# A change to a kernel

A Trainium2 kernel in Tile. Each change is traced through the code before it is run; then its result is given, and at the end why.

## The inputs

The reference program's inputs, by name, type and shape:

~~~text
x: float32 [6250, 256]
src: int32 [100000]
dst: int32 [100000]
edge_weight: float32 [100000]
L0_gnn_W: float32 [256, 256]
L0_gnn_b: float32 [256]
L0_mix_Wq: float32 [256, 256]
L0_mix_Wkv: float32 [512, 256]
L0_mix_Wproj: float32 [256, 256]
L0_mix_bproj: float32 [256]
L0_ffn_router_w: float32 [32, 256]
L0_ffn_router_b: float32 [32]
L0_ffn_W1: float32 [32, 256, 64]
L0_ffn_b1: float32 [32, 64]
L0_ffn_W2: float32 [32, 64, 256]
L0_ffn_b2: float32 [32, 256]
L1_gnn_W: float32 [256, 256]
L1_gnn_a_l: float32 [1, 4, 64]
L1_gnn_a_r: float32 [1, 4, 64]
L1_mix_kln_weight: float32 [8, 1, 32]
L1_mix_kln_bias: float32 [8, 1, 32]
L1_mix_vln_weight: float32 [8, 1, 32]
L1_mix_vln_bias: float32 [8, 1, 32]
L1_ffn_gate_w: float32 [256, 16]
L1_ffn_gate_b: float32 [16]
L1_ffn_w1: float32 [16, 256, 512]
L1_ffn_b1: float32 [16, 512]
L1_ffn_w2: float32 [16, 512, 256]
L1_ffn_b2: float32 [16, 256]
L1_ffn_gamma: float32 [256]
L1_ffn_beta: float32 [256]
~~~

## The kernel

This version passes the check below. Parts that the changes do not touch are left out, as marked.

~~~python
from contextlib import ExitStack
import concourse.bass as bass
import concourse.tile as tile
from concourse import mybir
from concourse.bass import ds
from concourse._compat import with_exitstack
F32 = mybir.dt.float32
I32 = mybir.dt.int32
U32 = mybir.dt.uint32
AF = mybir.ActivationFunctionType
OP = mybir.AluOpType
AX = mybir.AxisListType
PSUM = bass.MemoryType.PSUM
# ... lines 14 to 17 left out
P = 128
N = 6250
# ... lines 20 to 25 left out
GS = 256
NG = (E + NT * (GS - 1)) // GS
ES = NG * GS // P
# ... lines 29 to 34 left out
SC = 1024
LB = 13
GT = 32
B = P // 32
# ... lines 39 to 45 left out
def gps_kernel(ctx, tc, x, src, dst, edge_weight, g0_W, g0_b, m0_WqT, m0_WkvT, m0_WpT, m0_bp,
# ... lines 47 to 59 left out
    before = cst.tile([P, P], F32, name="before")
    nc.vector.tensor_scalar(before, iota, pcol, None, op0=OP.is_gt)
# ... lines 62 to 241 left out
        nc.vector.tensor_scalar(nt, nt, float(P), None, op0=OP.mult)
# ... lines 243 to 390 left out
        held = logits(0)
        for j, t0 in enumerate(range(0, NT, bt)):
# ... lines 393 to 566 left out
    with tc.tile_pool(name="l0", bufs=1) as lp:
# ... lines 568 to 576 left out
        with tc.tile_pool(name="w0", bufs=1) as wpl, tc.tile_pool(name="x0w", bufs=2) as xw, \
                tc.tile_pool(name="w0p", bufs=1, space=PSUM) as wps, \
                tc.tile_pool(name="x0p", bufs=2, space=PSUM) as xps:
# ... lines 580 to 648 left out
        with tc.tile_pool(name="g0w", bufs=4) as gw, tc.tile_pool(name="e0", bufs=1) as ep, \
                tc.tile_pool(name="e0t", bufs=3) as et, \
                tc.tile_pool(name="g0p", bufs=3, space=PSUM) as gps:
            def linear_attention():
                with tc.tile_pool(name="m0", bufs=1) as mp, tc.tile_pool(name="m0w", bufs=2) as mw:
# ... lines 654 to 664 left out
                    with tc.tile_pool(name="m0p", bufs=2, space=PSUM) as pps, \
                            tc.tile_pool(name="m0c", bufs=1, space=PSUM) as pcs:
                        cps = [pcs.tile([P, P + 1], F32, name=f"ctx{i}") for i in range(2)]
                        for t in range(NT):
# ... lines 669 to 671 left out
                            kv = pps.tile([P, 2 * C], F32, name="kv")
                            for c in range(2):
                                nc.tensor.matmul(kv, xT[:, c, :], wkv[:, c, :],
                                                 start=c == 0, stop=c == 1)
                            k = mw.tile([P, C], F32, name="k")
                            elu1(k, kv[:, :C], [P, C])
                            v1 = v1s[t % 3]
                            nc.scalar.copy(v1[:, :, :P], kv[:, C:].rearrange("p (h d) -> p h d", h=2))
# ... lines 680 to 688 left out
                    with tc.tile_pool(name="m0q", bufs=1, space=PSUM) as pps:
# ... lines 690 to 706 left out
                            at = mw.tile([P, 2, 4, 32], F32, name="at")
# ... lines 708 to 746 left out
    def general_sums():
        with tc.tile_pool(name="l0g", bufs=1) as lp:
# ... lines 749 to 766 left out
            with tc.tile_pool(name="u0", bufs=1) as up, tc.tile_pool(name="u0t", bufs=2) as ut, \
                    tc.tile_pool(name="u0p", bufs=1, space=PSUM) as ups:
                edge_sort(up, ut, ups)
            with tc.tile_pool(name="w0g", bufs=1) as wpl, \
                    tc.tile_pool(name="w0gp", bufs=1, space=PSUM) as wps:
                windows(wpl, wps, sw[1], 7, 0, [own0], [C], words0)
            with tc.tile_pool(name="g0gw", bufs=4) as gw, \
                    tc.tile_pool(name="g0gp", bufs=2, space=PSUM) as gps:
# ... lines 775 to 796 left out
    def experts(name, ne, nk, hid, w1_d, b1_d, w2_d, b2_d, rw_d, rb_d, ns, xs_d, ys_d, finish, beside=None):
# ... lines 798 to 800 left out
        with tc.tile_pool(name=name, bufs=1) as fp, tc.tile_pool(name=name + "w", bufs=2) as fw:
# ... lines 802 to 813 left out
            with tc.tile_pool(name=name + "p", bufs=2, space=PSUM) as pps, \
                    tc.tile_pool(name=name + "a", bufs=1) as fb:
# ... lines 816 to 823 left out
            with tc.tile_pool(name=name + "q", bufs=2, space=PSUM) as pps, \
                    tc.tile_pool(name=name + "b", bufs=1) as fb, \
                    tc.tile_pool(name=name + "v", bufs=3) as fv:
# ... lines 827 to 878 left out
    def lists1(pool, pps):
# ... lines 880 to 902 left out
        pen = pool.tile([P, SC], F32, name="pen")
        far = pen
# ... lines 905 to 911 left out
        nc.vector.tensor_tensor(pen, w, v, op=OP.is_equal)
        nc.vector.tensor_scalar(pen, pen, 1.0, -LOW, op0=OP.subtract, op1=OP.mult)
        sp = pool.tile([P, 2, SC // 32], F32, name="sp")
        nc.vector.tensor_copy(sp[:, 0], pen[:, ::32])
        nc.vector.tensor_reduce(sp[:, 1], pen.rearrange("p (j s) -> p j s", s=32)[:, :, 1:],
# ... lines 917 to 919 left out
        for d, val, s in ((pen_d, pen, SC), (q_d, sp[:, 0], SC // 32), (sp_d, sp[:, 1], SC // 32)):
# ... lines 921 to 943 left out
    def layer1_rows(ys_d):
        with tc.tile_pool(name="r1", bufs=1) as mp, tc.tile_pool(name="r1w", bufs=2) as mw, \
                tc.tile_pool(name="r1p", bufs=2, space=PSUM) as pps, \
                tc.tile_pool(name="r1l", bufs=1, space=PSUM) as lps:
# ... lines 948 to 960 left out
            with tc.tile_pool(name="li1", bufs=1) as lp:
# ... lines 962 to 965 left out
            def normed(t0):
                n = min(4, NT - t0)
                yg = mw.tile([P, 4, C], F32, name="yg")
                results(yg, ys_d, 0, t0, n)
                nc.vector.scalar_tensor_tensor(xs[:, t0:t0 + n, :], yg[:, :n, :], 0.0,
                                               xs[:, t0:t0 + n, :], op0=OP.max, op1=OP.add)
                nc.sync.dma_start(xs1_d[:, t0:t0 + n, :], xs[:, t0:t0 + n, :])
                xn = mw.tile([P, 4, C], F32, name="xn")
                layernorm(mw, xs[:, t0:t0 + n, :], xn, n)
                nc.scalar.dma_start(xr_d[:, t0:t0 + n, :], xn[:, :n, :])
                xTs = []
                for t in range(n):
                    xTs.append(turned(xn[:, t, :], "xT", 8))
                    nc.sync.dma_start(xnT_d[t0 + t], xTs[-1])
                return xTs
            def turned(a, name, bufs):
                p = pps.tile([P, 2, P], F32, name="tr", bufs=3)
                for c in range(2):
                    nc.tensor.transpose(p[:, c, :], a[:, c * P:(c + 1) * P], ident)
                o = mw.tile([P, 2, P], F32, name=name, bufs=bufs)
                nc.scalar.copy(o, p)
                return o
            ahead = normed(0)
            for t0 in range(0, NT, 4):
                xTs, ahead = ahead, normed(t0 + 4) if t0 + 4 < NT else None
                for t, xT in enumerate(xTs, t0):
                    r = rows(t)
                    hp = pps.tile([P, C], F32, name="hp")
                    for c in range(2):
                        nc.tensor.matmul(hp, xT[:, c, :], w1[:, c, :], start=c == 0, stop=c == 1)
                    h = mw.tile([P, C + 8], F32, name="h", bufs=4)
                    nc.vector.tensor_scalar(h[:, :C], hp, 0.0, None, op0=OP.min)
                    nc.vector.scalar_tensor_tensor(h[:, :C], hp, 0.0, h[:, :C],
                                                   op0=OP.max, op1=OP.add)
                    hT = turned(h, "hT", 2)
                    lr = pps.tile([P, 8], F32, name="lr")
                    for c in range(2):
                        nc.tensor.matmul(lr, hT[:, c, :], alr[:, c, :], start=c == 0, stop=c == 1)
                    nc.scalar.copy(h[:, C:], lr)
                    nc.sync.dma_start(h_d[t * P:t * P + r, :], h[:r, :CR])
                    nc.sync.dma_start(hl_d[t * P:(t + 1) * P, :], h[:, CR:])
    def order1():
        with tc.tile_pool(name="e1", bufs=1) as ep, tc.tile_pool(name="e1t", bufs=3) as et, \
                tc.tile_pool(name="e1p", bufs=1, space=PSUM) as eps_:
            for _ in edge_order(ep, et, eps_, srt1, 1):
                pass
    experts("f0", 32, 1, 64, f0_W1, f0_b1, f0_W2, f0_b2, f0_rwT, f0_rb,
            *slots_f0, layer1_rows, order1)
    xpool.close()
    with tc.tile_pool(name="g1", bufs=1) as gp, tc.tile_pool(name="g1b", bufs=2) as gw:
        idx1 = gp.tile([P, 8 * QB], I32, name="idx1")
        lo1 = gp.tile([P, 8 * QB], F32, name="lo1")
        hl = gp.tile([P, NT + 1, 4], F32, name="hl")
        nc.sync.dma_start(idx1, idx_d)
        nc.sync.dma_start(lo1, lo_d)
        nc.sync.dma_start(hl, hl_d.rearrange("(t p) k -> p t k", p=P))
        hlf = hl.rearrange("p t k -> p (t k)")
        zc = gp.tile([P, 1], F32, name="zc")
        nc.vector.memset(zc, 0.0)
        nc.scalar.copy(acc, zc.to_broadcast([P, (NT + 1) * CR]))
        with tc.tile_pool(name="g1bp", bufs=1, space=PSUM) as pps:
            exi = pps.tile([P, 2 * 4 * GT + P], F32, name="exi")
            exs = [exi[:, i * 4 * GT:(i + 1) * 4 * GT].rearrange("p (t k) -> p t k", k=4)
                   for i in range(2)]
            iop = exi[:, 8 * GT:]
            nc.vector.tensor_copy(iop, iota)
            def keys_values():
                with tc.tile_pool(name="m1", bufs=1) as mp, tc.tile_pool(name="m1w", bufs=2) as mw:
                    kw, kb = (mp.tile([P, 2], F32, name=n) for n in ("kw", "kb"))
                    vw, vb = (mp.tile([P, 2, P], F32, name=n) for n in ("vw", "vb"))
                    with nc.allow_non_contiguous_dma(reason="a word of each feature"):
                        for t, d in ((kw, m1_kw), (kb, m1_kb)):
                            nc.sync.dma_start(t, d.rearrange("(h p) -> p h", p=P))
                    for t, d in ((vw, m1_vw), (vb, m1_vb)):
                        nc.sync.dma_start(t.rearrange("p h c -> p (h c)"), bass.AP(
                            tensor=d.tensor, offset=d.offset, ap=[[0, P], [1, C]]))
                    same = mp.tile([P, P], F32, name="same")
                    nc.vector.memset(same, 0.0)
                    for j in range(4):
                        nc.vector.memset(same[32 * j:32 * j + 32, 32 * j:32 * j + 32], 1.0)
                    us = [mp.tile([P, 2, 2, P + 1], F32, name=f"u{i}") for i in range(3)]
                    for u in us:
                        nc.vector.memset(u[:, :, :, P:], 1.0)
                    with tc.tile_pool(name="m1c", bufs=1, space=PSUM) as pcs:
                        kvp = [pcs.tile([P, P + 1], F32, name=f"kv{i}") for i in range(2)]
                        for t0 in range(0, NT, 2):
                            n = min(2, NT - t0)
                            xr = mw.tile([P, 2, C], F32, name="xr", bufs=3)
                            nc.sync.dma_start(xr[:, :n, :], xr_d[:, t0:t0 + n, :])
                            yield
                            heads = lambda a: a[:, :n, :].rearrange("p t (j d) -> p (t j) d", d=32)
                            over = lambda a: a[:, :8 * n, None].to_broadcast([P, 8 * n, 32])
                            sm = mw.tile([P, 16], F32, name="sm")
                            nc.vector.tensor_reduce(sm[:, :8 * n], heads(xr), AX.X, OP.add)
                            nc.vector.scalar_tensor_tensor(heads(xr), over(sm), -1.0 / 32, heads(xr),
                                                           op0=OP.mult, op1=OP.add)
                            sq = mw.tile([P, 2, C], F32, name="sq")
                            nc.scalar.activation(sq[:, :n, :], xr[:, :n, :], AF.Square)
                            yield
                            sd = mw.tile([P, 16], F32, name="sd")
                            nc.vector.tensor_reduce(sd[:, :8 * n], heads(sq), AX.X, OP.add)
                            nc.scalar.activation(sd[:, :8 * n], sd[:, :8 * n], AF.Sqrt,
                                                 scale=1.0 / 31)
                            yield
                            nc.vector.tensor_scalar(sd[:, :8 * n], sd[:, :8 * n], LN_EPS, None,
                                                    op0=OP.add)
                            nc.vector.reciprocal(sd[:, :8 * n], sd[:, :8 * n])
                            u = us[t0 // 2 % 3]
                            for t in range(n):
                                nc.vector.tensor_tensor(
                                    u[:, t, :, :P].rearrange("p h (j d) -> p h j d", d=32),
                                    xr[:, t].rearrange("p (h j d) -> p h j d", h=2, d=32),
                                    sd[:, 8 * t:8 * t + 8].rearrange("p (h j) -> p h j", h=2)
                                    [:, :, :, None].to_broadcast([P, 2, 4, 32]), op=OP.mult)
                            for t in range(n):
                                r = rows(t0 + t)
                                for h in range(2):
                                    nc.tensor.matmul(kvp[h], u[:r, t, h, :P], u[:r, t, h, :],
                                                     start=t0 + t == 0, stop=t0 + t == NT - 1)
                            yield
                        for h in range(2):
                            kv = mw.tile([P, P], F32, name="kvs")
                            su = mw.tile([P, 1], F32, name="su")
                            nc.vector.tensor_copy(su, kvp[h][:, P:])
                            nc.vector.tensor_tensor(kv, kvp[h][:, :P], vw[:, h, :], op=OP.mult)
                            nc.vector.scalar_tensor_tensor(kv, vb[:, h, :], su, kv,
                                                           op0=OP.mult, op1=OP.add)
                            nc.vector.tensor_scalar(kv, kv, kw[:, h:h + 1], None, op0=OP.mult)
                            srow = pps.tile([P, P], F32, name="p4", bufs=1)
                            nc.tensor.matmul(srow, su.to_broadcast([P, P]), ident,
                                             start=True, stop=True)
                            rv = mw.tile([P, P], F32, name="rv")
                            nc.vector.tensor_tensor(rv, srow, vw[:, h, :], op=OP.mult)
                            nc.vector.scalar_tensor_tensor(rv, vb[:, h, :], float(N), rv,
                                                           op0=OP.mult, op1=OP.add)
                            nc.vector.scalar_tensor_tensor(kv, rv, kb[:, h:h + 1], kv,
                                                           op0=OP.mult, op1=OP.add)
                            nc.vector.scalar_tensor_tensor(kv, kv, 1.0 / N, same,
                                                           op0=OP.mult, op1=OP.mult)
                            nc.vector.tensor_add(kvm[:, h, :], kv, ident)
                            yield
            hws = [gp.tile([P, 8, 32], F32, name=f"hw{i}") for i in range(2)]
            for hw in hws:
                nc.vector.memset(hw, 0.0)
            def rows_to(t0, n):
                hg = []
                for u in range(0, n, 8):
                    h8 = gw.tile([P, 8, CR], F32, name="h8", bufs=8)
                    for i in range(min(8, n - u)):
                        t = t0 + u + i
                        gather(h8[:, i, :], h_d, idx1[:, t:t + 1])
                    hg.append(h8)
                return hg
            def own_logits(t0, n):
                pen = gw.tile([P, 33], F32, name="pen", bufs=3)
                fr = gw.tile([4, 2, GT * B], F32, name="fr", bufs=3)
                if n < GT:
                    nc.vector.memset(pen, LOW)
                for b in range(B):
                    nc.sync.dma_start(pen[32 * b:32 * b + n, :], bass.AP(
                        tensor=pen_d.tensor, offset=pen_d.offset + t0 * P + 32 * b,
                        ap=[[P, n], [1, 33]]))
                nc.sync.dma_start(fr[:, :, :n * B], bass.AP(
                    tensor=fr_d.tensor, offset=fr_d.offset + t0 * B,
                    ap=[[0, 4], [TS * B, 2], [1, n * B]]))
                brk = gw.tile([P, 2, 4, 32], F32, name="brk", bufs=3)
                for d in range(2):
                    nc.vector.tensor_copy(brk[:, d], pen[:, None, d:d + 32].to_broadcast([P, 4, 32]))
                    nc.vector.memset(brk[:, d, :, 31 * d:31 * d + 1], LOW)
                ofs = group_values(own1[1], t0 // 8, DVE, (NT - 1) * 4, (n + 7) // 8)
                hw = hws[t0 // GT % 2]
                p4 = pps.tile([32, 4 * P], F32, name="p4", bufs=1)
                nj = (n + 3) // 4
                for u in range(0, n, 8):
                    m = min(8, n - u)
                    q = (t0 + u) // 8
                    on = bass.AP(tensor=hw.tensor, offset=hw.offset + 33 * (u // 4),
                                 ap=[hw.ap[0], [33, 2], [8, 4]])
                    for k in range(2):
                        own = hlf[:, 4 * k:][:, ds(ofs[u // 8], 4)][:, None, :].to_broadcast([P, 2, 4])
                        if k == 0:
                            nc.vector.tensor_scalar(on, own, in1[0][:, q:q + 1], None, op0=OP.mult)
                        else:
                            nc.vector.scalar_tensor_tensor(on, own, in1[1][:, q:q + 1], on,
                                                           op0=OP.mult, op1=OP.add)
                    ST = gw.tile([P, 8 * P], F32, name="ST", bufs=4)
                    nc.sync.dma_start(ST[:, :m * P], bass.AP(
                        tensor=lob_d.tensor, offset=lob_d.offset + (t0 + u) * P,
                        ap=[[0, P], [1, m * P]]))
                    nc.vector.tensor_scalar(ST[:, :m * P], ST[:, :m * P], pcol, None,
                                            op0=OP.is_equal)
                    for j in range(0, m, 4):
                        w = min(4, m - j) * P
# ... lines 1159 to 1169 stand in the diff
                for b in range(B):
                    nc.sync.dma_start(alz[32 * b:32 * b + n], bass.AP(
                        tensor=al_d.tensor, offset=al_d.offset + 4 * t0 * P + 32 * b,
                        ap=[[P, n], [GT * P, 4], [1, 32]]))
                return alz
            def weigh(t0, n, hg, alz, pen, fr, brk, before_):
                z = gw.tile([P, 4, GT], F32, name="z")
                if n < GT:
                    nc.vector.memset(z, LOW)
                for u in range(0, n, 8):
                    m = min(8, n - u)
                    nc.vector.tensor_copy(z[:, :, u:u + m].rearrange("p k t -> p t k"),
                                          hg[u // 8][:, :m, C:])
                zs, zl, zt = (gw.tile([P, 4, 32], F32, name=q) for q in ("zs", "zl", "zt"))
                flat = lambda a: a.rearrange("p k s -> p (k s)")
                nc.vector.transpose(flat(zs), flat(z))
                nc.vector.tensor_add(zs, zs, alz)
                for o in (zt, zl):
                    nc.vector.scalar_tensor_tensor(o, zs, 0.2, zs, op0=OP.mult, op1=OP.max)
                def scans():
                    f = gw.tile([P, 2, 4, 32], F32, name="fv")
                    nc.vector.tensor_tensor_scan(flat(f[:, 0]), flat(brk[:, 0]), flat(zt), LOW,
                                                 op0=OP.add, op1=OP.max)
                    nc.vector.tensor_tensor_scan(flat(f[:, 1])[:, ::-1], flat(brk[:, 1])[:, ::-1],
                                                 flat(zt)[:, ::-1], LOW, op0=OP.add, op1=OP.max)
                    return f
                f = scans()
                nc.vector.tensor_copy(ends[:, 0, :4], f[:, 0, :, 31])
                nc.vector.tensor_copy(ends[:, 1, :4], f[:, 1, :, 0])
                et = gw.tile([P, 2, 32], F32, name="et")
                nc.vector.transpose(et.rearrange("p a t -> p (a t)"),
                                    ends.rearrange("p a t -> p (a t)"))
                ab = gw.tile([4, 2, GT, B], F32, name="ab")
                for b in range(B):
                    nc.vector.tensor_copy(ab[:, :, :, b], et[32 * b:32 * b + 4])
                nr = n * B
                xy = gw.tile([4, 260], F32, name="xy")
                if before_ is None:
                    nc.vector.memset(xy[:, 0:1], LOW)
                else:
                    nc.vector.tensor_copy(xy[:, 0:1], before_)
                if n < GT:
                    nc.vector.memset(xy[:, 1:], LOW)
                else:
                    nc.vector.memset(xy[:, 129 + nr:130 + nr], LOW)
                row_ = lambda a: ab[:, a].rearrange("p t b -> p (t b)")[:, :nr]
                nc.vector.tensor_tensor_scan(xy[:, 1:1 + nr], fr[:, 0, :nr], row_(0), xy[:, 0:1],
                                             op0=OP.add, op1=OP.max)
                nc.vector.tensor_tensor_scan(xy[:, 129:129 + nr][:, ::-1], fr[:, 1, :nr][:, ::-1],
                                             row_(1)[:, ::-1], LOW, op0=OP.add, op1=OP.max)
                sc = gw.tile([4, 1], F32, name="sc")
                nc.vector.tensor_tensor(sc, xy[:, 0:1], xy[:, 129:130], op=OP.max)
                nc.vector.tensor_tensor(sc, xy[:, 0:1], sc, op=OP.subtract)
                for b in range(B):
                    o = turn[32 * b:32 * b + 4]
                    nc.vector.tensor_copy(o[:, 0:2, :], bass.AP(
                        tensor=xy.tensor, offset=xy.offset + b, ap=[xy.ap[0], [130, 2], [B, 32]]))
                    nc.vector.tensor_copy(o[:, 2, :], sc.to_broadcast([4, 32]))
                tr = gw.tile([P, 3, 32], F32, name="trn")
                nc.vector.transpose(tr.rearrange("p a t -> p (a t)"),
                                    turn.rearrange("p a t -> p (a t)"))
                for a, i in ((0, 0), (1, 31)):
                    nc.vector.scalar_tensor_tensor(zt[:, :, i], tr[:, a, :4], pen[:, 32 * a:32 * a + 1],
                                                   zt[:, :, i], op0=OP.add, op1=OP.max)
                f = scans()
                nc.vector.tensor_tensor(f[:, 0], f[:, 0], f[:, 1], op=OP.max)
                nc.vector.tensor_tensor(zl, zl, f[:, 0], op=OP.subtract)
                nc.vector.transpose(flat(z), flat(zl))
                for u in range(0, n, 8):
                    m = min(8, n - u)
                    nc.scalar.activation(exs[t0 // GT % 2][:, u:u + m, :],
                                         z[:, :, u:u + m].rearrange("p k t -> p t k"), AF.Exp)
                fc = None
                if before_ is not None:
                    fc = gw.tile([P, 4], F32, name="fc")
                    nc.scalar.activation(fc, tr[:, 2, :4], AF.Exp)
                    nc.vector.tensor_scalar(fc, fc, 1.0, in1[2][:, t0 // 8:t0 // 8 + 1],
                                            op0=OP.subtract, op1=OP.mult)
                    nc.vector.tensor_scalar(fc, fc, 1.0, None, op0=OP.add)
                return xy[:, nr:nr + 1], fc
            def scaled(t0, fc):
                off = group_values(own1[0], t0 // 8, DVE, (NT - 1) * CR, 1)
                a = acc[:, ds(off[0], CR)]
                nc.vector.tensor_tensor(
                    a[:, :C].rearrange("p (k d) -> p k d", k=4),
                    a[:, :C].rearrange("p (k d) -> p k d", k=4),
                    fc[:, :, None].to_broadcast([P, 4, 64]), op=OP.mult)
                nc.vector.tensor_tensor(a[:, C:], a[:, C:], fc, op=OP.mult)
            def added(t0, pss):
                off = group_values(own1[0], t0 // 8, DVE, (NT - 1) * CR, len(pss))
                for g, ps in enumerate(pss):
                    q = t0 // 8 + g
                    for a, k in ((acc, in1[0]), (acc[:, CR:], in1[1])):
                        a = a[:, ds(off[g], CR)]
                        nc.vector.scalar_tensor_tensor(a, ps, k[:, q:q + 1], a,
                                                       op0=OP.mult, op1=OP.add)
                    yield
            def gain(t0, n, hg, fc, due):
                ex = exs[t0 // GT % 2]
                pss = []
                for u in range(0, n, 8):
                    m = min(8, n - u)
                    h8 = hg[u // 8]
                    v = h8[:, :m, :C].rearrange("p i (k d) -> p i k d", k=4)
                    nc.vector.tensor_tensor(
                        v, v, ex[:, u:u + m, :, None].to_broadcast([P, m, 4, 64]), op=OP.mult)
                    nc.scalar.copy(h8[:, :m, C:], ex[:, u:u + m, :])
                    next(due, None)
                    S = gw.tile([P, 8, P], F32, name="S", bufs=4)
                    nc.vector.tensor_tensor(
                        S[:, :m, :], iop[:, None, :].to_broadcast([P, m, P]),
                        lo1[:, t0 + u:t0 + u + m, None].to_broadcast([P, m, P]), op=OP.is_equal)
                    ps = pps.tile([P, CR], F32, name="ps", bufs=4)
                    for i in range(m):
                        nc.tensor.matmul(ps, S[:, i, :], h8[:, i, :], start=i == 0, stop=i == m - 1)
                    pss.append(ps)
                    beside.step()
                for _ in due:
                    pass
                if fc is not None:
                    scaled(t0, fc)
                return added(t0, pss)
            class Steps:
                def __init__(self, gen, rate):
                    self.gen, self.rate, self.due = gen, rate, 0.0
                def step(self):
                    self.due += self.rate
                    while self.due >= 1.0:
                        next(self.gen, None)
                        self.due -= 1.0
                def rest(self):
                    for _ in self.gen:
                        pass
            beside = Steps(keys_values(), 1.1)
            ends = gw.tile([P, 2, 32], F32, name="ends", bufs=1)
            nc.vector.memset(ends, 0.0)
            turn = gw.tile([P, 3, 32], F32, name="turn", bufs=1)
# ... lines 1307 to 1318 stand in the diff
                for _ in due:
                    pass
                beside.rest()
    def general_attention():
        pen_d = tc.dram_tile([(ES + 1) * P], F32, name="pen_g")
        q_d = tc.dram_tile([ES * B + 1], F32, name="q_g")
        sp_d = tc.dram_tile([ES * B], F32, name="sp_g")
        fr_d = tc.dram_tile([2, ES * B], F32, name="fr_g")
        with ExitStack() as ctx_edge:
            gp = ctx_edge.enter_context(tc.tile_pool(name="gg", bufs=1))
            own1 = [gp.tile([1, NG], I32, name=f"own1_{i}") for i in range(2)]
            hl = gp.tile([P, NT, 4], F32, name="hl")
            lo1 = gp.tile([P, ES], F32, name="lo1")
            idx1 = gp.tile([P, ES], I32, name="idx1")
            nc.sync.dma_start(hl, hl_d[:NT * P, :].rearrange("(t p) k -> p t k", p=P))
            def words1(pool, wi, nt, put, g, n):
                view = srtx[:(NW + 1) * GS].rearrange("(w s) -> w s", s=GS)
                raw = pool.tile([P, GS + 1], I32, name="raw", bufs=2)
                wn = pool.tile([P, 1], I32, name="wn", bufs=2)
                nc.vector.tensor_scalar(wn, wi, 1.0, None, op0=OP.add)
                gather(raw[:, 1:], view, wn)
                wb = pool.tile([P, 1], I32, name="wb", bufs=2)
                nc.vector.tensor_scalar(wb, wi, 1.0, None, op0=OP.max)
                prev = pool.tile([P, GS], I32, name="prev", bufs=2)
                gather(prev, view, wb)
                nc.vector.tensor_copy(raw[:, 0:1], prev[:, GS - 1:])
                it = pool.tile([P, GS], I32, name="it", bufs=2)
                nc.vector.tensor_scalar(it, raw[:, 1:], (1 << LB) - 1, None, op0=OP.bitwise_and)
                is_ = pool.tile([P, GS + 1], I32, name="is", bufs=2)
                nc.vector.tensor_scalar(is_, raw, LB, None, op0=OP.arith_shift_right)
                val = [pool.tile([P, GS], F32, name=f"val{k}") for k in range(2)]
                nc.vector.tensor_copy(val[0], it)
                nc.vector.tensor_scalar(val[1], is_[:, 1:], nt, float(TAG >> LB), op0=OP.subtract,
                                        op1=OP.subtract)
                put(val[0], idx1)
                put(val[1], lo1)
                pen = pool.tile([P, GS], F32, name="pen", bufs=2)
                nc.vector.tensor_tensor(pen, is_[:, 1:], is_[:, :GS], op=OP.is_equal)
                nc.vector.tensor_scalar(pen, pen, 1.0, -LOW, op0=OP.subtract, op1=OP.mult)
                sp = pool.tile([P, 2, 2 * B], F32, name="sp", bufs=2)
                nc.vector.tensor_copy(sp[:, 0, :], pen[:, ::32])
                nc.vector.tensor_reduce(sp[:, 1, :], pen.rearrange("p (j s) -> p j s", s=32)[:, :, 1:],
                                        AX.X, OP.min)
                g0 = g * P
                nc.sync.dma_start(pen_d[g0 * GS:(g0 + n) * GS].rearrange("(g s) -> g s", s=GS), pen[:n, :])
                for k, d in enumerate((q_d, sp_d)):
                    nc.sync.dma_start(d[2 * B * g0:2 * B * (g0 + n)].rearrange("(g j) -> g j", j=2 * B),
                                      sp[:n, k, :])
            with tc.tile_pool(name="w1", bufs=1) as wpl, \
                    tc.tile_pool(name="w1p", bufs=1, space=PSUM) as wps:
                windows(wpl, wps, srt1, LB + 7, TAG >> (LB + 7), own1, [4, CR], words1)
                last = wpl.tile([1, P], F32, name="last")
                nc.vector.memset(last, LOW)
                nc.sync.dma_start(pen_d[ES * P:].rearrange("(o s) -> o s", o=1), last)
                nc.sync.dma_start(q_d[ES * B:].rearrange("(o s) -> o s", o=1), last[:, 0:1])
                qs = wpl.tile([2 * B, 3, NG], F32, name="qs")
                for k, d in enumerate((q_d[:ES * B], q_d[1:], sp_d)):
                    nc.sync.dma_start(qs[:, k, :], d.rearrange("(p c) -> p c", p=2 * B))
                for k in range(2):
                    nc.vector.tensor_add(qs[:, k, :], qs[:, k, :], qs[:, 2, :])
                    nc.sync.dma_start(fr_d[k:k + 1, :].rearrange("o (p c) -> p (o c)", p=2 * B),
                                      qs[:, k, :])
            nc.vector.memset(acc, 0.0)
            hlf = hl.rearrange("p t k -> p (t k)")
            with tc.tile_pool(name="g1b", bufs=2) as gw, \
                    tc.tile_pool(name="g1bp", bufs=2, space=PSUM) as pps:
                def onehot(t0, m):
                    S = gw.tile([P, 4, P], F32, name="S", bufs=3)
                    nc.vector.tensor_tensor(
                        S[:, :m, :], iota[:, None, :].to_broadcast([P, m, P]),
                        lo1[:, t0:t0 + m, None].to_broadcast([P, m, P]), op=OP.is_equal)
                    return S
                def fetch(t0, n):
                    hg = []
                    for u in range(0, n, 8):
                        h8 = gw.tile([P, 8, CR], F32, name="hg", bufs=8)
                        for i in range(min(8, n - u)):
                            t = t0 + u + i
                            gather(h8[:, i, :], h_d, idx1[:, t:t + 1])
                        hg.append(h8)
                    pen = gw.tile([P, 33], F32, name="pen")
                    fr = gw.tile([4, 2, GT * B], F32, name="fr")
                    cq = gw.tile([P, 2], F32, name="cq")
                    if n < GT:
                        nc.vector.memset(pen, LOW)
                    for b in range(B):
                        nc.sync.dma_start(pen[32 * b:32 * b + n, :], bass.AP(
                            tensor=pen_d.tensor, offset=pen_d.offset + t0 * P + 32 * b,
                            ap=[[P, n], [1, 33]]))
                    nc.sync.dma_start(fr[:, :, :n * B], bass.AP(
# ... lines 1409 to 1412 left out
                    brk = gw.tile([P, 2, 4, 32], F32, name="brk")
                    for d in range(2):
                        nc.vector.tensor_copy(brk[:, d], pen[:, None, d:d + 32].to_broadcast([P, 4, 32]))
                        nc.vector.memset(brk[:, d, :, 31 * d:31 * d + 1], LOW)
# ... lines 1417 to 1435 left out
                    return hg, pe, pen, fr, cq, brk
                def weigh(t0, n, hg, pe, pen, fr, cq, brk, before_):
# ... lines 1438 to 1450 left out
                    def scans():
                        f = gw.tile([P, 2, 4, 32], F32, name="fv")
                        nc.vector.tensor_tensor_scan(flat(f[:, 0]), flat(brk[:, 0]), flat(zt), LOW,
                                                     op0=OP.add, op1=OP.max)
                        nc.vector.tensor_tensor_scan(flat(f[:, 1])[:, ::-1], flat(brk[:, 1])[:, ::-1],
# ... lines 1456 to 1477 left out
                    nc.vector.tensor_tensor_scan(xy[:, 1:1 + nr], fr[:, 0, :nr], row_(0), xy[:, 0:1],
                                                 op0=OP.add, op1=OP.max)
                    nc.vector.tensor_tensor_scan(xy[:, 129:129 + nr][:, ::-1], fr[:, 1, :nr][:, ::-1],
# ... lines 1481 to 1492 left out
                    for a, i in ((0, 0), (1, 31)):
                        nc.vector.scalar_tensor_tensor(zt[:, :, i], tr[:, a, :4], pen[:, 32 * a:32 * a + 1],
# ... lines 1495 to 1504 left out
                    if before_ is not None:
                        fc = gw.tile([P, 4], F32, name="fc")
                        nc.scalar.activation(fc, tr[:, 2, :4], AF.Exp)
                        nc.vector.tensor_scalar(fc, fc, 1.0, cq[:, 1:2], op0=OP.subtract, op1=OP.mult)
                        nc.vector.tensor_scalar(fc, fc, 1.0, None, op0=OP.add)
                        off = group_values(own1[1], t0 // 2, DVE, (NT - 1) * CR, 1)
                        a = acc[:, ds(off[0], CR)]
                        nc.vector.tensor_tensor(
                            a[:, :C].rearrange("p (k d) -> p k d", k=4),
                            a[:, :C].rearrange("p (k d) -> p k d", k=4),
                            fc[:, :, None].to_broadcast([P, 4, 64]), op=OP.mult)
                        nc.vector.tensor_tensor(a[:, C:], a[:, C:], fc, op=OP.mult)
# ... lines 1517 to 1539 left out
                chunks = [(t, min(GT, ES - t)) for t in range(0, ES, GT)]
                held, most = fetch(*chunks[0]), None
                for i, (t0, n) in enumerate(chunks):
                    ahead = fetch(*chunks[i + 1]) if i + 1 < len(chunks) else None
                    most = weigh(t0, n, *held, most)
# ... lines 1545 to 1553 left out
    for t0 in range(0, NT, CH):
        nc.sync.dma_start(xs[:, t0:t0 + CH, :], xs1_d[:, t0:t0 + CH, :])
    def expert_pairs(ne, nk, hid, w1_d, b1_d, w2_d, b2_d, rw_d, rb_d, ns, xs_d, ys_d):
# ... lines 1557 to 1559 left out
        with ExitStack() as ctx1:
# ... lines 1561 to 1566 left out
            with tc.tile_pool(name="f1w", bufs=1) as wp_:
# ... lines 1568 to 1572 left out
                with tc.tile_pool(name="f1a", bufs=2) as fw, tc.tile_pool(name="f1b", bufs=1) as fb, \
                        tc.tile_pool(name="f1p", bufs=2, space=PSUM) as pps:
# ... lines 1575 to 1610 left out
                with tc.tile_pool(name="f1x", bufs=1) as fb, tc.tile_pool(name="f1v", bufs=2) as fv, \
                        tc.tile_pool(name="f1q", bufs=2, space=PSUM) as pps:
# ... lines 1613 to 1667 left out
            with tc.tile_pool(name="f1f", bufs=2) as fw:
# ... lines 1669 to 1691 left out
def _program(inputs):
# ... lines 1693 to 1696 left out
    for name in _INS:
# ... lines 1698 to 1704 left out
        args.append(nc.dram_tensor(f"in_{name}", a.shape, mybir.dt.from_np(a.dtype),
                                   kind="ExternalInput").ap())
    args.append(nc.dram_tensor("out_0", (N, C), F32, kind="ExternalOutput").ap())
# ... lines 1708 to 1715 left out
~~~

## The check

Each version is built for the chip and then run in the instruction-level simulator with its race detector on. The run must end, and the outputs must be finite and agree with the reference within bounds. A version can fail by a data race, a semaphore race, a deadlock, NaN or inf, wrong values, a read of memory that it has not written, or a refusal by the build. The simulator fills memory that was never written with NaN and refuses most reads of bytes that still belong to an earlier tile. Tile gives a tile its slot at its first write; tiles of one tag take their slots in the order in which the code first writes them, while other ready work may be reordered; a deadlock over slots is found when the kernel is built.

## Change 1, to the kernel above

~~~diff
--- before.py
+++ after.py
@@ -1159,11 +1159,11 @@
                         i = (u + j) // 4
                         nc.tensor.matmul(p4[:, :w], hw[:, i, :], ST[:, j * P:j * P + w],
                                          start=i == 0, stop=i == nj - 1)
+                return p4, pen, fr, brk
+            def own_part(t0, n, p4):
                 a4 = gw.tile([32, 4 * P], F32, name="a4")
                 nc.scalar.copy(a4, p4)
                 nc.scalar.dma_start(al_d[t0 // GT].rearrange("k (j s) -> (k j) s", s=4 * P), a4)
-                return pen, fr, brk
-            def own_part(t0, n):
                 alz = gw.tile([P, 4, 32], F32, name="alz")
                 if n < GT:
                     nc.vector.memset(alz, 0.0)
@@ -1307,12 +1307,14 @@
             nc.vector.memset(turn, 0.0)
             chunks = [(t, min(GT, TS - t)) for t in range(0, TS, GT)]
             with tc.manual_schedule():
-                hgs, lgs, most, due = [], [], None, iter(())
+                hgs, lgs, als, most, due = [], [], [], None, iter(())
                 for i in range(len(chunks) + 2):
                     if i >= 2:
                         t0, n = chunks[i - 2]
-                        most, fc = weigh(t0, n, hgs[i - 2], own_part(t0, n), *lgs[i - 2], most)
+                        most, fc = weigh(t0, n, hgs[i - 2], als[i - 2], *lgs[i - 2][1:], most)
                         due = gain(t0, n, hgs[i - 2], fc, due)
+                    if 1 <= i <= len(chunks):
+                        als.append(own_part(*chunks[i - 1], lgs[i - 1][0]))
                     if i < len(chunks):
                         hgs.append(rows_to(*chunks[i]))
                         lgs.append(own_logits(*chunks[i]))
~~~

### Trace

1. The diff, hunk by hunk.
 - Hunk 1: `own_logits` now returns `p4, pen, fr, brk`. The copy `nc.scalar.copy(a4, p4)` and the DMA from `a4` to `al_d` move into `own_part(t0, n, p4)`. Touched: PSUM tag `p4` (`bufs=1`), SBUF tags `a4` and `alz`, DRAM `al_d`.
 - Hunk 2: a list `als` is added. `weigh` takes `als[i - 2]` and `lgs[i - 2][1:]`. `own_part` for chunk i-1 runs after `weigh` and `gain` of chunk i-2, and before `rows_to`/`own_logits` of chunk i.

2. Do the indices match? At i=0 only `rows_to` and `own_logits` of chunk 0 run. At i=1 `own_part` of chunk 0 fills `als[0]`, then `own_logits(1)` runs. At i=2 `weigh(0)` reads `als[0]`, then `als[1]` is filled. At i=len(chunks) the last `als` entry is filled, and at i=len+1 it is read. `lgs[..][1:]` is `pen, fr, brk`, in the order of the parameters of `weigh`. The indices are sound.

3. Are the SBUF slots enough? `alz` and `a4` have the pool's 2. `alz(i-2)` is last read in `weigh(i-2)`, before `alz(i-1)` is first written, so one would do. `pen`, `fr` and `brk` have 3, and their last reader still precedes `own_logits(i)`. This closes.

4. Is `a4` fully defined? The copy reads all 512 columns of `p4`. With u=0 and j=0, m is 8 in a full chunk, so w=512 and `start` is true there; later matmuls add over part of those columns. ScalarE may read PSUM, and the move does not change the operands. `al_d` is written in `own_part` and read in that same call, so the write precedes the read in code order. This closes.

5. Who else uses tag `p4` in `pps`? `p4 = pps.tile([32, 4 * P], F32, name="p4", bufs=1)` is one. `srow = pps.tile([P, P], F32, name="p4", bufs=1)` in `keys_values` is the other, in the same single slot. Before the change, `p4` was written and read inside one `own_logits` call, with no `beside.step()` between. Now it stays live from `own_logits(i-1)` to `own_part` at trip i, and `gain(i-2)` with its `beside.step()` calls lies between. Can `srow` be first written inside that window?

6. Count the generator. With N=6250 and P=128, NT is 49 by ceiling (its line is left out). `range(0, NT, 2)` has 25 trips of 4 yields, so 100. The 101st `next` runs h=0 with its `srow`, and the 102nd runs h=1. `Steps(keys_values(), 1.1)` is stepped once per 8 tiles, so the 101st call comes at step 92 (101.2) and the 102nd at step 93 (102.3).

7. Is step 92 reached in the loop? That needs about 729 tiles or more. E and TS are left out. `pen` in `lists1` is [P, SC] with SC=1024, giving up to 1024 tiles; if that is a power-of-two sort size, TS exceeds 512. A rate of 1.1 for 102 calls points to somewhat under 100 groups of eight, which would finish the generator within the loop. Otherwise `beside.rest()` runs `srow` after the last `own_part`, and nothing would collide. The first case is likelier.

8. Follow it. Step 92 is the last of four in `gain` of chunk 22, at i=24. `p4` of chunk 23 was written at i=23, and its only reader `nc.scalar.copy(a4, p4)` comes later at i=24. The first write of `srow`, `nc.tensor.matmul(srow, ...)`, needs the slot, which is released only after that copy. The loop is under `tc.manual_schedule()`; if that keeps written order, the copy cannot precede the matmul, and the allocation waits on an instruction behind it.

9. Could only per-engine order be kept, letting ScalarE run ahead? At step 92 no ScalarE work after `srow` precedes the copy, so that one could resolve. Step 93 is the first of `gain` of chunk 23, with `p4` of chunk 24 held (if there is one). There, `rv` on VectorE waits for `srow`, and the next groups' `nc.scalar.copy(h8[:, :m, C:], ...)` precede the `a4` copy. Those share `h8` with VectorE products queued behind `rv`, so a cycle remains if the two column ranges count as overlapping.

10. PSUM gives no slack: `exi` 1 bank, `ps` 4, `p4` 1, `kvp` 2, eight in all.

11. Weighing: data flow, shapes and SBUF slots close. The single `p4` slot, held across `beside.step()`, does not. The forecast is a slot deadlock found at build; the open points are the edge count and how far `manual_schedule` fixes order.

Verdict before the run: it deadlocks (chance of passing: 21 in 100).

### Result

The version deadlocked.

~~~text
DeadlockException: Deadlock detected!
Tile p4_33197 (needed by I-33198, InstMatmult from kernel.py::1095) is waiting for a slot of tag 'p4' (without tag= or offset=, a tile's tag is its name) of pool 'g1bp' (bufs=1); all of that tag's slots are held by p4_33094.
If the tiles on a line above must be live at the same time, raise bufs= for their tag or give some of them another tag.
  line 1715, in kernel: nc, arrays = _program(inputs)
  line 1710, in _program: with tile.TileContext(nc) as tc:
~~~

## Trying a fix

Steps 8 and 9 found this. `p4_33197` is `srow`, since kernel.py::1095 counts to `nc.tensor.matmul(srow, ...)`; `p4_33094` is the logits tile awaiting the later `a4` copy. `srow` needs another home: PSUM is full, but `kvp[h]` is finished once `su` and `kv` are taken.

~~~diff
--- before.py
+++ after.py
@@ -1092,5 +1092,5 @@
                                                            op0=OP.mult, op1=OP.add)
                             nc.vector.tensor_scalar(kv, kv, kw[:, h:h + 1], None, op0=OP.mult)
-                            srow = pps.tile([P, P], F32, name="p4", bufs=1)
+                            srow = kvp[h][:, :P]
                             nc.tensor.matmul(srow, su.to_broadcast([P, P]), ident,
                                              start=True, stop=True)
~~~

Tag `p4` now serves only `own_logits`, and each copy in `own_part` precedes the next tile. `srow` allocates nothing; its `start=True` matmul waits for both reads of `kvp[h]`, overwrites all 128 columns that `rv` reads, and leaves the other head's bank alone. PSUM stays at eight banks. The remaining risk is a hidden wait or race in the delayed copy and DMA chain, and it looks small. Chance of passing: 88 in 100.

The patched version passed the check.

The run confirms that the patch cures the fault: `srow` and the logits tile no longer share a slot, and the reused columns give right values. Which `srow` had stopped it does not tell; the patched version was not run on a chip. It keeps the whole change. It gives up one freedom: the `srow` matmul overwrites columns that the `kv` product reads, so it waits for that product. No other printed place needs mending.

## Why change 1 failed

By the message, a tile that needs a slot waits while other tiles hold all slots of its tag; with `bufs=1` one suffices to hold them. Before the change, `nc.scalar.copy(a4, p4)` stood inside `own_logits`, with no `beside.step()` between first write and last read. After it, the copy stands in `own_part` one trip later, behind the `beside.step()` calls of `gain`, and `srow` asked for the slot in between. On reuse of `kvp[h]`, the Trainium skill's PSUM page says that a group's first matmul, here the one with `start=True`, clears the written-bits of its region and overwrites the elements that it writes.

On a chip. The build stops while the instructions are being ordered, so no program exists and nothing reaches a chip.

The trace in hindsight. Steps 5, 6, 8 and 9 decided it, and their counts hold: 25 trips of 4 yields, calls 101 and 102 at steps 92 and 93, and in step 7 the 729 tiles.

Step 4 is false in "later matmuls add over part of those columns": in a full chunk all eight matmuls have w=512 and cover every column.

Step 7 rested on left-out lines and a guess for TS. The result settles that `srow` was reached while an earlier tile of tag `p4` was held, so not in `beside.rest()`. Step 8's "if that keeps written order" and step 9's overlap of `h8` columns stay open, as does which `srow` stopped. The patched version passes without settling them, since `srow` no longer takes a slot.

To carry over. When a change keeps all slots of a tag held across other code, such as a call that advances a generator, list every tile of that tag that this code can first write there, and check whether it gets that far before the last reader of a held tile.
